# A change to a kernel

A Trainium2 kernel in raw Bass. Each change is traced through the code before it is run; then its result is given, and at the end why.

## The inputs

The reference program's inputs, by name, type and shape:

~~~text
x: float32 [3125, 256]
src: int32 [50000]
dst: int32 [50000]
edge_weight: float32 [50000]
L0_gnn_eps: float32 []
L0_gnn_W1: float32 [256, 512]
L0_gnn_b1: float32 [512]
L0_gnn_g1: float32 [512]
L0_gnn_beta1: float32 [512]
L0_gnn_W2: float32 [512, 1024]
L0_gnn_b2: float32 [1024]
L0_gnn_g2: float32 [1024]
L0_gnn_beta2: float32 [1024]
L0_gnn_W3: float32 [1024, 512]
L0_gnn_b3: float32 [512]
L0_gnn_g3: float32 [512]
L0_gnn_beta3: float32 [512]
L0_gnn_W4: float32 [512, 256]
L0_gnn_b4: float32 [256]
L0_ffn_router_w1: float32 [256, 128]
L0_ffn_router_b1: float32 [128]
L0_ffn_router_w2: float32 [128, 6]
L0_ffn_router_b2: float32 [6]
L0_ffn_expert_w1: float32 [6, 256, 256]
L0_ffn_expert_b1: float32 [6, 256]
L0_ffn_expert_w2: float32 [6, 256, 256]
L0_ffn_expert_b2: float32 [6, 256]
L0_ffn_expert_w3: float32 [6, 256, 256]
L0_ffn_expert_b3: float32 [6, 256]
L1_gnn_kernel: float32 [256, 256]
L1_gnn_bias: float32 [256]
L1_ffn_attention_mask: float32 [8, 1, 1, 128]
L1_ffn_wr: float32 [256, 1]
L1_ffn_br: float32 [1]
L1_ffn_w1: float32 [256, 1024]
L1_ffn_b1: float32 [1024]
L1_ffn_w2: float32 [1024, 256]
L1_ffn_b2: float32 [256]
L2_gnn_W1l: float32 [512, 256]
L2_gnn_b1: float32 [512]
L2_gnn_W1r: float32 [512, 256]
L2_gnn_W2l: float32 [256, 512]
L2_gnn_b2: float32 [256]
L2_gnn_W2r: float32 [256, 512]
L2_ffn_W_gat: float32 [256, 16]
L2_ffn_att_src: float32 [4, 4]
L2_ffn_att_dst: float32 [4, 4]
L2_ffn_b_gat: float32 [16]
L2_ffn_ln_gamma: float32 [16]
L2_ffn_ln_beta: float32 [16]
L2_ffn_W1: float32 [4, 256, 512]
L2_ffn_b1: float32 [4, 512]
L2_ffn_W2: float32 [4, 512, 256]
L2_ffn_b2: float32 [4, 256]
L2_ffn_edge_index: int32 [2, 32768]
L3_gnn_W: float32 [256, 256]
L3_gnn_b: float32 [256]
L3_ffn_gate_w: float32 [256, 16]
L3_ffn_gate_b: float32 [16]
L3_ffn_w1: float32 [16, 256, 512]
L3_ffn_b1: float32 [16, 512]
L3_ffn_w2: float32 [16, 512, 256]
L3_ffn_b2: float32 [16, 256]
L3_ffn_gamma: float32 [256]
L3_ffn_beta: float32 [256]
~~~

## The kernel

This version passes the check below. Parts that the changes do not touch are left out, as marked.

~~~python
from contextlib import ExitStack
import numpy as np
import concourse.bass as bass
import concourse.mybir as mybir
F32 = mybir.dt.float32
I32 = mybir.dt.int32
U32 = mybir.dt.uint32
ALU = mybir.AluOpType
ACT = mybir.ActivationFunctionType
AX = mybir.AxisListType
N = 3125
P = 125
NT = N // P
# ... lines 14 to 46 left out
class Steps:
    def __init__(self, eng, sem):
        self.eng, self.sem, self.n, self.turn = eng, sem, 0, 0
    def done(self, ins):
        ins.then_inc(self.sem, 1)
        self.n += 1
    def then(self, ins):
        self.done(ins)
        self.eng.wait_ge(self.sem, self.turn + self.n)
# ... lines 56 to 58 left out
    def lag(self, ins, behind):
        self.done(ins)
        self.eng.wait_ge(self.sem, self.turn + self.n - behind)
    def all(self):
        self.eng.wait_ge(self.sem, self.turn + self.n)
    def enter(self, i, each):
        self.first, self.each, self.turn = self.n, each, i * each
    def leave(self, turns):
        assert self.n == self.first + self.each, (self.n - self.first, self.each)
        self.n, self.turn = self.first + self.each * turns, 0
# ... lines 69 to 102 left out
    def take(self, *shape, rows=LANES, dtype=None):
        words = int(np.prod(shape))
        assert self.at + words <= self.end, (self.at, words, self.end)
        v = self.t[0:rows, self.at:self.at + words]
        self.at += words
        if dtype is not None:
            v = v.bitcast(dtype)
        if len(shape) == 2:
            v = v.rearrange("p (a b) -> p a b", a=shape[0])
        elif len(shape) == 3:
            v = v.rearrange("p (a b c) -> p a b c", a=shape[0], b=shape[1])
        return v
def over(ap, n):
    return ap.unsqueeze(2).to_broadcast([ap.shape[0], ap.shape[1], n])
def across(ap, n):
    return ap.unsqueeze(1).to_broadcast([ap.shape[0], n, ap.shape[1]])
def constants(nc, ctx, arena):
# ... lines 120 to 122 left out
    c = {
        "ident": sb("ident", [LANES, LANES]),
        "ones": sb("ones", [LANES, LANES]),
        "before": early.take(LANES),
        "after": sb("after", [LANES, LANES]),
        "zeros": arena[:, YT_AT:YT_AT + ZEROS],
        "lane": sb("lane", [LANES, LANES]),
# ... lines 130 to 134 left out
    with Phase(nc, "const") as ph:
        s = ph.sem("set")
        block = ph.block()
        @block.gpsimd
        def _(pool):
            st = Steps(pool, s)
            pool.memset(c["ident"], 0.0).then_inc(s, 1)
            pool.memset(c["ones"], 1.0).then_inc(s, 1)
            pool.memset(c["before"], 0.0).then_inc(s, 1)
            pool.iota(c["lane_i"], pattern=[[1, LANES]], base=0, channel_multiplier=0).then_inc(s, 1)
            pool.iota(c["tile_i"], pattern=[[1, T_MAIN]], base=0, channel_multiplier=0).then_inc(s, 1)
            st.n = 5
            pool.wait_ge(s, 5)
            st.done(pool.affine_select(out=c["ident"], in_=c["ident"], compare_op=ALU.not_equal, fill=1.0,
                                       base=0, pattern=[[-1, LANES]], channel_multiplier=1))
            st.done(pool.affine_select(out=c["before"], in_=c["before"], compare_op=ALU.is_ge, fill=1.0,
                                       base=0, pattern=[[-1, LANES]], channel_multiplier=1))
            st.done(pool.affine_select(out=c["after"], in_=c["ones"], compare_op=ALU.is_ge, fill=0.0,
                                       base=-1, pattern=[[-1, LANES]], channel_multiplier=1))
            pool.wait_ge(s, 8)
        @block.vector
        def _(dve):
            dve.wait_ge(s, 5)
            dve.tensor_copy(c["lane"], c["lane_i"])
            dve.tensor_copy(c["tile"], c["tile_i"])
            dve.memset(c["zeros"], 0.0)
    return c
class Scatter:
    def __init__(self, c, a, parts, n_each, table):
        self.dma, self.table, self.parts, self.n_each = c["pool_dma"], table, parts, n_each
        self.turns, self.at = n_each // STEP, 0
        assert self.turns * STEP == n_each
        self.place(a)
    def place(self, a):
        self.rec = a.take(self.n_each, 4, rows=self.parts)
        self.slot = a.take(self.n_each, rows=self.parts, dtype=I32)
        self.rec_ring = a.take(2, GROUP, 4, rows=self.parts)
        self.slot_ring = a.take(2, GROUP, rows=self.parts, dtype=I32)
    def run(self, ph, pool, turns=None):
        turns = self.turns - self.at if turns is None else turns
        copied = ph.sem("ring_copied")
        counts = ph.sem("ring_turns")
        def turn(i, at, first=False):
            for h in range(2):
                if not first:
                    self.dma.wait(pool, h, at * GROUP)
                of = (at * 2 + h) * GROUP
                pool.tensor_copy(self.rec_ring[:, h, :, :], self.rec[:, bass.ds(of, GROUP), :])
                pool.tensor_copy(self.slot_ring[:, h, :], self.slot[:, bass.ds(of, GROUP)]).then_inc(copied, 1)
                pool.wait_ge(copied, i * 2 + (h + 1))
                pool.sem_inc(counts, 1)
                for j in range(GROUP):
                    pool.indirect_dma_start(
                        self.table,
                        bass.IndirectOffsetOnAxis(ap=self.slot_ring[:, h, j:j + 1].bitcast(U32), axis=0),
                        self.rec_ring[:, h, j, :], None).then_inc(self.dma.sems[h], 16)
        first = 0
        if self.at == 0:
            turn(0, 0, first=True)
            first = 1
        if turns > first:
            with pool.Fori(first, turns) as i:
                turn(i, i + self.at)
        self.at += turns
        if self.at == self.turns:
            for h in range(2):
                self.dma.wait(pool, h, self.turns * GROUP)
                self.dma.finished(h, self.turns * GROUP)
def beside_work(ph, block, job):
    if job is not None:
        @block.gpsimd
        def _(pool):
            job[0].run(ph, pool, job[1])
def bucket_sort(nc, name, c, arena, key, other, weight, parts, tiles, place_scale, scatter, places, spill=None, beside=None,
                clear=None):
    n_each = key.shape[0] // parts
    table, rec, slot_i = scatter.table, scatter.rec, scatter.slot
    a = Arena(arena, X_AT, EARLY_AT)
    key_i = a.take(n_each, rows=parts, dtype=I32)
    oth_i = a.take(n_each, rows=parts, dtype=I32)
    wgt = a.take(n_each, rows=parts)
    key_f = a.take(n_each, rows=parts)
    bucket = a.take(n_each, rows=parts)
# ... lines 218 to 224 stand in the diff
    tiles_of = a.take(NT)
    upto = a.take(NT)
    first = a.take(NT)
    cmp = shared[0:1, 0:NT * tiles].rearrange("p (t b) -> p t b", b=NT)
    place_f = a.take(tiles, rows=1)
    with Phase(nc, name) as ph:
        loaded = ph.sem("edges_loaded")
        step = ph.sem("dve_step")
        counted = ph.sem("counted")
        padded = ph.sem("pads_set")
        table_clear = ph.sem("table_clear")
        slots_ready = ph.sem("slots_ready")
        cleared = ph.sem("clear_done")
        spilled = ph.sem("spilled")
        ps = ph.psum("sums", [LANES, 2, 512])
        block = ph.block()
        @block.sync
        def _(sp):
            view = lambda v: v.rearrange("(p i) -> p i", p=parts)
            sp.dma_start(key_i, view(key)).then_inc(loaded, 16)
            sp.dma_start(oth_i, view(other)).then_inc(loaded, 16)
            if weight is not None:
                sp.dma_start(wgt, view(weight)).then_inc(loaded, 16)
            sp.wait_ge(padded, 1)
            sp.dma_start(table.rearrange("(p t) c -> p (t c)", p=LANES),
                         pads.rearrange("p t c -> p (t c)")).then_inc(table_clear, 16)
            sp.wait_ge(table_clear, 16)
            if clear is not None:
                words = clear.shape[0] * D // LANES
                view = clear.rearrange("(p r) d -> p (r d)", p=LANES)
                for at in range(0, words, ZEROS):
                    sp.dma_start(view[:, at:at + ZEROS], c["zeros"]).then_inc(cleared, 16)
                sp.wait_ge(cleared, 16 * (words // ZEROS))
        @block.vector
        def _(dve):
            st = Steps(dve, step)
            dve.memset(pads, 0.0).then_inc(step, 1)
            st.n = 1
            dve.wait_ge(step, 1)
            dve.memset(pads[:, :, 1], -1.0).then_inc(padded, 1)
            dve.wait_ge(loaded, 32 if weight is None else 48)
            st.then(dve.tensor_copy(key_f, key_i))
            st.then(dve.tensor_scalar(bucket, key_f, -float(P // 2), 1.0 / P, ALU.add, ALU.mult))
            st.then(dve.tensor_scalar_add(bucket, bucket, ROUND))
            st.then(dve.tensor_scalar_add(bucket, bucket, -ROUND))
            st.done(dve.tensor_copy(rec[:, :, 0].bitcast(I32), oth_i))
            st.done(dve.tensor_copy(rec[:, :, 3].bitcast(I32), key_i))
            if weight is None:
                st.done(dve.memset(rec[:, :, 2], 0.0))
# ... lines 274 to 284 stand in the diff
            st.then(dve.tensor_scalar_add(tiles_of, tiles_of, ROUND))
            st.then(dve.tensor_scalar_add(tiles_of, tiles_of, -ROUND))
            st.then(dve.tensor_tensor_scan(upto, c["ones"][:, 0:NT], tiles_of, 0.0, ALU.mult, ALU.add))
# ... lines 288 to 301 stand in the diff
            st.then(dve.tensor_reduce(place_f, cmp, AX.X, ALU.add))
            st.then(dve.tensor_scalar(places, place_f, float(NT - 1), float(place_scale), ALU.min, ALU.mult))
        @block.tensor
        def _(pe):
            pe.wait_ge(step, 1 + 8 + NT)
            pe.matmul(ps[:, 0, 0:NT], c["ones"][0:parts, :], total, start=True, stop=True)
            pe.matmul(ps[:, 1, 0:NT], c["before"][0:parts, :], total, start=True, stop=True).then_inc(counted, 1)
        beside_work(ph, block, beside)
        if spill is None:
            return
        @block.scalar
        def _(act):
            act.wait_ge(slots_ready, 1)
            for to, of in zip(spill, (flat(rec), slot_i)):
                act.dma_start(to, of).then_inc(spilled, 16)
            act.wait_ge(spilled, 32)
def degrees(nc, name, c, a, scatter, degree, beside):
    parts, n_each = scatter.parts, scatter.n_each
    bf16 = mybir.dt.bfloat16
    key = a.take(n_each, rows=parts)
    bucket = a.take(n_each, rows=parts)
    by_target = a.take(2, GROUP * P // 2, rows=parts).bitcast(bf16).rearrange("p h (g c) -> p h g c", g=GROUP)
    by_bucket = a.take(2, GROUP * 13, rows=parts).bitcast(bf16).rearrange("p h (g c) -> p h g c", g=GROUP)
    with Phase(nc, name) as ph:
        step, ready, used = (ph.sem(x) for x in ("dve_step", "group_ready", "group_used"))
        ps = ph.psum("deg", [LANES, 512])
        block = ph.block()
        beside_work(ph, block, beside)
        @block.vector
        def _(dve):
            st = Steps(dve, step)
            st.then(dve.tensor_copy(key, scatter.rec[:, :, 3].bitcast(I32)))
            st.then(dve.tensor_tensor(bucket, key, scatter.rec[:, :, 1], ALU.subtract))
            st.then(dve.tensor_scalar_mul(bucket, bucket, 1.0 / P))
            st.then(dve.tensor_scalar_add(bucket, bucket, ROUND))
            st.then(dve.tensor_scalar_add(bucket, bucket, -ROUND))
            with dve.Fori(0, scatter.turns) as i:
                for h in range(2):
                    dve.wait_ge(used, i * 2 + (h + 1))
                    at = (i * 2 + h) * GROUP
                    dve.tensor_tensor(by_target[:, h, :, :], over(scatter.rec[:, bass.ds(at, GROUP), 1], P),
                                      across(c["lane"][0:parts, 0:P], GROUP), ALU.is_equal)
                    dve.tensor_tensor(by_bucket[:, h, :, 0:NT], over(bucket[:, bass.ds(at, GROUP)], NT),
                                      across(c["lane"][0:parts, 0:NT], GROUP), ALU.is_equal).then_inc(ready, 1)
            dve.wait_ge(used, 2 * scatter.turns + 2)
            st.then(dve.tensor_copy(degree, ps[0:P, 0:NT]))
        @block.tensor
        def _(pe):
            pe.sem_inc(used, 2)
            def turn(i, first=False, final=False):
                for h in range(2):
                    pe.wait_ge(ready, i * 2 + (h + 1))
                    for j in range(GROUP):
                        last = pe.matmul(ps[0:P, 0:NT], by_target[:, h, j, :], by_bucket[:, h, j, 0:NT],
                                         start=(first and h == 0 and j == 0), stop=(final and h == 1 and j == GROUP - 1))
                    last.then_inc(used, 1)
            turn(0, first=True)
            with pe.Fori(1, scatter.turns - 1) as i:
                turn(i)
            turn(scatter.turns - 1, final=True)
def records(view, table):
    return view, table.rearrange("(t p) c -> p t c", p=LANES)
def load(nc, name, loads):
    with Phase(nc, name) as ph:
        s = ph.sem("loaded")
        block = ph.block()
        @block.sync
        def _(sp):
            for to, of in loads:
                sp.dma_start(to, of).then_inc(s, 16)
            sp.wait_ge(s, 16 * len(loads))
def graph_sum(nc, name, c, arena, rows, rec, places, acc, tiles, weighted, bias=None, arrived=(), table=None):
    a = Arena(arena, TMP_AT, REC_AT)
    msg = a.take(RING, GROUP, D)
    hot = a.take(RING, GROUP, P)
    own = a.take(RING, GROUP, 4)
    bodies = tiles // (RING * GROUP)
    with Phase(nc, name) as ph:
        turns = ph.sem("pool_turns")
        idx_ready = [ph.sem(f"idx_ready{h}") for h in range(RING)]
# ... lines 382 to 385 left out
        step = ph.sem("dve_step")
# ... lines 387 to 391 left out
        def _(sp):
            if bias is not None:
                sp.dma_start(bias[0], bias[1].unsqueeze(0).to_broadcast([P, D])).then_inc(bias_loaded, 16)
# ... lines 395 to 403 left out
        def _(act):
            with act.Fori(0, bodies) as i:
                if table is not None:
                    act.wait_ge(loaded, i * 16 + 16)
                for h in range(RING):
                    act.wait_ge(summed, i * QUADS + (2 * h + 2))
                    act.copy(own[:, h, :, :], rec[:, bass.ds((i * RING + h) * GROUP, GROUP), :])\
                       .then_inc(idx_ready[h], 1)
        @block.gpsimd
        def _(pool):
            with pool.Fori(0, bodies) as i:
# ... lines 415 to 423 left out
        def _(pe):
            pe.sem_inc(summed, QUADS)
            with pe.Fori(0, bodies) as i:
                for h in range(RING):
                    pe.wait_ge(hot_ready[h], i + 1)
                    gathered.wait(pe, h, i * GROUP + GROUP)
                    for q in range(2):
                        pe.wait_ge(freed, i * QUADS + (2 * h + q + 1))
                        for j in range(4):
                            t = 4 * q + j
                            last = pe.matmul(ps[0:P, q, j, :], hot[:, h, t, :], msg[:, h, t, :],
# ... lines 435 to 439 left out
        def _(dve):
# ... lines 441 to 447 left out
            def one_hot(i, h):
                dve.wait_ge(summed, i * QUADS + (2 * h + 2))
                dve.wait_ge(idx_ready[h], i + 1)
                if weighted:
                    for j in range(GROUP):
                        hit = dve.tensor_scalar(hot[:, h, j, :], c["lane"][:, 0:P], own[:, h, j, 1:2], own[:, h, j, 2:3],
                                                ALU.is_equal, ALU.mult)
                else:
                    hit = dve.tensor_tensor(hot[:, h, :, :], over(own[:, h, :, 1], P), across(c["lane"][:, 0:P], GROUP),
                                            ALU.is_equal)
                hit.then_inc(hot_ready[h], 1)
            def add_group(i, h):
                _, place = nc.values_load_multi_w_load_instructions(
                    places[0:1, bass.ds((i * RING + h) * GROUP, GROUP)], engines=(mybir.EngineType.DVE,),
                    min_val=0, max_val=(NT - 1) * D)
                for q in range(2):
                    dve.wait_ge(summed, i * QUADS + (QUADS + 2 * h + q + 1))
                    for j in range(4):
                        to = acc[:, bass.ds(place[4 * q + j], D)]
# ... lines 467 to 470 left out
            with dve.Fori(0, bodies - 1) as i:
                st.enter(i, RING * GROUP)
# ... lines 473 to 475 left out
            st.leave(bodies - 1)
# ... lines 477 to 483 left out
def to_features(nc, name, c, arena, y, yt, prepare, table=None, loads=(), roots=None, beside=None, later=(), arrived=(),
                combine=None, product=None):
    with Phase(nc, name) as ph:
        loaded = ph.sem("loaded")
        step = ph.sem("dve_step")
# ... lines 489 to 502 left out
        def _(sp):
            for to, of in loads:
                sp.dma_start(to, of).then_inc(loaded, 16)
            if product is not None:
                w, w_dram, bias, out, out_table = product
                sp.dma_start(w, w_dram.rearrange("(k p) f -> p k f", p=LANES)).then_inc(weights, 16)
                if bias is not None:
                    sp.dma_start(bias[0], bias[1].unsqueeze(0).to_broadcast([P, D])).then_inc(weights, 16)
# ... lines 511 to 536 left out
            def take(first, n):
                for t in range(first, first + n):
                    dve.wait_ge(multiplied, t + 1)
                    of = ps[0:P, 4 + t % 4, 0:D]
                    if bias is None:
                        dve.tensor_copy(out[:, t, :], of).then_inc(taken, 1)
                    else:
                        dve.tensor_tensor(out[:, t, :], bias[0], of, ALU.add).then_inc(taken, 1)
# ... lines 545 to 601 left out
def row_statistics(dve, st, x, stats, mean, root, spare, tiles=range(NT), before=None):
    for t in tiles:
        if before is not None:
            before(t)
        st.done(dve.bn_stats(stats[:, t, :], x[:, t, :]))
    st.all()
# ... lines 608 to 617 left out
def layer_norm(nc, name, c, arena, x, y, yt, table=None, loads=(), beside=None, plus=None, later=(), arrived=(),
               combine=None, a=None, product=None):
# ... lines 620 to 622 left out
    def prepare(dve, st, quad_ready, asked, rooted, take=None):
# ... lines 624 to 645 left out
        for q, (first, n) in enumerate(quads()):
# ... lines 647 to 656 left out
    to_features(nc, name, c, arena, y, yt, prepare, table, loads, roots=root, beside=beside,
                later=later, arrived=arrived, combine=combine, product=product)
def dense(nc, name, products, bias, out, func, stats=None, beside=None):
    m = out.shape[1]
    with Phase(nc, name) as ph:
# ... lines 662 to 674 left out
        def _(pe):
            pe.wait_ge(loaded, 16 * len(products) + 16)
            def chunk(n, at, cols):
                for fo in range(m):
                    pe.wait_ge(free, n * m + (fo + 1))
                    parts = [(rhs, w, k) for rhs, w, _ in products for k in range(w.shape[1])]
                    for i, (rhs, w, k) in enumerate(parts):
                        last = pe.matmul(ps[:, fo, 0:cols], w[:, k, fo * LANES:(fo + 1) * LANES],
                                         rhs[:, k, bass.ds(at, cols)], start=(i == 0), stop=(i == len(parts) - 1))
                    last.then_inc(multiplied, 1)
            with pe.Fori(0, FULL) as n:
# ... lines 686 to 688 left out
        def _(act):
# ... lines 690 to 693 left out
            def chunk(n, at, cols):
                for fo in range(m):
                    act.wait_ge(multiplied, n * m + (fo + 1))
                    act.activation(out[:, fo, bass.ds(at, cols)], ps[:, fo, 0:cols], func,
                                   bias=bias[0][:, fo:fo + 1]).then_inc(free, 1)
            with act.Fori(0, FULL) as n:
# ... lines 700 to 702 left out
        def _(dve):
            if stats is None:
                return
            def chunk(n, at, cols):
                for fo in range(m):
                    dve.wait_ge(free, n * m + (m + fo + 1))
                    dve.bn_stats(stats[:, fo, bass.ds(n * 6, 6)], out[:, fo, bass.ds(at, cols)])
            with dve.Fori(0, FULL) as n:
                chunk(n, n * CHUNK, CHUNK)
            chunk(FULL, FULL * CHUNK, N - FULL * CHUNK)
def batch_norm_elu(nc, name, a, h, stats, gamma, beta, beside=None, later=()):
# ... lines 714 to 717 left out
    with Phase(nc, name) as ph:
        loaded = ph.sem("loaded")
        step = ph.sem("dve_step")
# ... lines 721 to 736 left out
        def _(dve):
            st = Steps(dve, step)
            for f in range(m):
                st.done(dve.bn_aggr(mv[:, f, :], stats[:, f, :]))
# ... lines 741 to 765 left out
def project(nc, name, ht, w, w_dram, out, bias=None, add=False, table=None, arrives={}, later=()):
    with Phase(nc, name) as ph:
# ... lines 768 to 770 left out
        step = ph.sem("dve_step")
# ... lines 772 to 777 left out
        def _(sp):
            sp.dma_start(w, w_dram.rearrange("(k p) f -> p k f", p=LANES)).then_inc(loaded, 16)
            if bias is not None:
                sp.dma_start(bias[0], bias[1].unsqueeze(0).to_broadcast([P, D])).then_inc(loaded, 16)
# ... lines 782 to 816 left out
def experts(nc, name, c, a, yt, target, hidden, last_w, gates, bias_gates, last_b, count, func, beside=None):
# ... lines 818 to 840 left out
    with Phase(nc, name) as ph:
# ... lines 842 to 850 left out
        step = ph.sem("dve_step")
# ... lines 852 to 863 left out
        def _(sp):
            sp.dma_start(lb_sb, last_b).then_inc(small_loaded, 16)
            with sp.Fori(0, turns) as i:
                for h in range(2):
                    e = i * 2 + h
                    sp.wait_ge(multiplied[-1], i * per_turn + (h + 1) * len(pairs))
                    for j, (w, b) in enumerate(hidden):
                        sp.dma_start(w_sb[j][:, h, :, :],
                                     w[bass.ds(e, 1), :, :].rearrange("e (k p) f -> p (e k) f", p=LANES))\
                            .then_inc(loaded[h], 16)
                        with nc.allow_non_contiguous_dma(reason="a column of biases"):
                            sp.dma_start(b_sb[j][:, h, :], b[bass.ds(e, 1), :].rearrange("e (m p) -> p (e m)", p=LANES))\
                                .then_inc(loaded[h], 16)
                    sp.dma_start(wl_sb[:, h, :, :],
                                 last_w[bass.ds(e, 1), :, :].rearrange("e (k p) f -> p (e k) f", p=LANES))\
                        .then_inc(loaded[h], 16)
        @block.tensor
        def _(pe):
# ... lines 882 to 898 left out
            with pe.Fori(0, turns) as i:
# ... lines 900 to 932 left out
        def _(act):
# ... lines 934 to 938 left out
            with act.Fori(0, turns) as i:
# ... lines 940 to 951 left out
        def _(dve):
            st = Steps(dve, step)
            for t in range(NT):
                dve.wait_ge(b_m, t + 1)
                st.done(dve.tensor_tensor(target[:, t, :], target[:, t, :], ps_o[0:P, t % OUT_BANKS, 0, :], ALU.add))
            dve.wait_ge(step, NT)
            dve.sem_inc(added, per_turn)
            with dve.Fori(0, turns) as i:
                dve.wait_ge(added, i * per_turn + per_turn)
                for h in range(2):
                    dve.tensor_copy(gate[:, h, :], gates[:, :, bass.ds(i * 2 + h, 1)].rearrange("p t e -> p (t e)"))\
# ... lines 963 to 973 left out
PAIR_TILE = 256
# ... lines 975 to 979 left out
def send_to_experts(nc, name, c, a, y, one, two, slots, expert_of, table):
# ... lines 981 to 983 left out
    run = a.take(NT, e, rows=P)
    total = a.take(e, rows=P)
    tiles_of, upto, first = a.take(e), a.take(e), a.take(e)
# ... lines 987 to 991 left out
    before = a.take(LANES)
    with Phase(nc, name) as ph:
        step, counted, ready, set_ = (ph.sem(x) for x in ("dve_step", "counted", "slots_ready", "constants_set"))
# ... lines 995 to 999 left out
        def _(dve):
# ... lines 1001 to 1003 left out
            tt_total = dve.tensor_reduce(total, both.rearrange("p t e -> p e t"), AX.X, ALU.add)
# ... lines 1005 to 1009 left out
            st.then(dve.tensor_tensor_scan(upto, c["ones"][:, 0:e], tiles_of, 0.0, ALU.mult, ALU.add))
# ... lines 1011 to 1013 left out
            for x in range(e):
                st.done(dve.tensor_tensor_scan(run[:, :, x], c["ones"][0:P, 0:NT], both[:, :, x], first[0:P, x:x + 1],
                                               ALU.mult, ALU.add))
            st.all()
            for i, pick in enumerate((one, two)):
                st.then(tt(both, pick, run, ALU.mult))
# ... lines 1020 to 1028 left out
        def _(pe):
            pe.wait_ge(totals, 1)
            pe.wait_ge(set_, 4)
            pe.matmul(ps[:, 0, 0:e], c["ones"][0:P, :], total, start=True, stop=True)
            pe.matmul(ps[:, 1, 0:e], before[0:P, :], total, start=True, stop=True).then_inc(counted, 1)
# ... lines 1034 to 1048 left out
def run_experts(nc, name, c, a, table, expert_of, hidden, last, out_table, func):
# ... lines 1050 to 1065 left out
    with Phase(nc, name) as ph:
        weights = [[ph.sem(f"weights{s}_loaded{h}") for h in range(2)] for s in layers]
        last_weights = [ph.sem(f"last_weights_loaded{h}") for h in range(2)]
        rows = [ph.sem(f"rows_loaded{h}") for h in range(2)]
# ... lines 1070 to 1083 left out
        def _(sp):
            def load_rows(t, h):
                sp.dma_start(xs[h], rows_in[bass.ds(t, 1)].rearrange("t p s d -> p (t s) d")).then_inc(rows[h], 16)
            def load_tile(t, h, more=True):
                ex = sp.value_load(expert_of[0:1, bass.ds(t, 1)], min_val=0, max_val=e - 1)
                for s in layers:
# ... lines 1090 to 1092 left out
                    sp.dma_start(w_sb[s][h], w[bass.ds(ex, 1), :, :].rearrange("e (k p) f -> p (e k) f", p=LANES))\
                      .then_inc(weights[s][h], 16)
                    with nc.allow_non_contiguous_dma(reason="a column of biases"):
                        sp.dma_start(b_sb[s][h], b[bass.ds(ex, 1), :].rearrange("e (m p) -> p (e m)", p=LANES))\
# ... lines 1097 to 1102 left out
                sp.dma_start(wl_sb[h], last[0][bass.ds(ex, 1), :, :].rearrange("e (k p) f -> p (e k) f", p=LANES))\
                  .then_inc(last_weights[h], 16)
                sp.dma_start(bl_sb[h], last[1][bass.ds(ex, 1), :].to_broadcast([LANES, D]))\
                  .then_inc(last_weights[h], 16)
            load_rows(0, 0)
            with sp.Fori(0, turns - 1) as i:
# ... lines 1109 to 1113 left out
        def _(pe):
            def turn(t, h):
                pe.wait_ge(rows[h], (t - h) * 8 + 16)
                for s in range(2):
                    for k in range(DK):
                        done = pe.transpose(ps_t[:, k, s * LANES:(s + 1) * LANES], xs[h][:, s, k * LANES:(k + 1) * LANES],
                                            c["ident"])
                done.then_inc(turned, 1)
            def layer(s, t, h):
# ... lines 1123 to 1129 left out
                for m in range(units):
                    pe.wait_ge(hidden_written[s], t * units + (units + m + 1))
                    for k in range(ins[s]):
                        done = pe.matmul(ps_h[s][:, m, 0:PAIR_TILE], w_sb[s][h][:, k, m * LANES:(m + 1) * LANES],
                                         of[:, k, :], start=(k == 0), stop=(k == ins[s] - 1))
                    done.then_inc(multiplied[s], 1)
            def output(t, h):
# ... lines 1137 to 1139 left out
                for s in range(2):
                    for m in range(units):
                        done = pe.matmul(ps_o[:, h, s, :], hid[-1][h][:, m, s * LANES:(s + 1) * LANES], wl_sb[h][:, m, :],
                                         start=(m == 0), stop=(m == units - 1))
                done.then_inc(last_done, 1)
# ... lines 1145 to 1159 left out
            with pe.Fori(1, turns - 1) as i:
# ... lines 1161 to 1166 left out
        def _(act):
# ... lines 1168 to 1185 left out
            with act.Fori(0, turns - 1) as i:
# ... lines 1187 to 1191 left out
        def _(dve):
            dve.sem_inc(written, 2)
            with dve.Fori(0, turns) as i:
# ... lines 1195 to 1201 left out
        def _(pool):
            pool.sem_inc(counts, 2)
            def store(t, h):
                pool.wait_ge(written, t + 3)
                pool.dma_start(rows_out[bass.ds(t, 1)].rearrange("t p s d -> p (t s) d"), res[h])\
# ... lines 1207 to 1209 left out
            with pool.Fori(1, turns) as i:
# ... lines 1211 to 1221 left out
        self.rows = a.take(RING, 2, D, rows=P)
# ... lines 1223 to 1245 left out
def last_norm(nc, name, a, combine, x, y, gamma, beta, out):
# ... lines 1247 to 1249 left out
    with Phase(nc, name) as ph:
        loaded, step, asked, rooted, ready, stored = (
            ph.sem(s) for s in ("loaded", "dve_step", "root_asked", "root_ready", "quad_ready", "stored"))
# ... lines 1253 to 1255 left out
        def _(dve):
# ... lines 1257 to 1259 left out
            def normalize(q, first, n):
# ... lines 1261 to 1263 left out
                for t in range(first, first + n):
                    st.done(dve.tensor_scalar(y[:, t, :], y[:, t, :], mean[:, t:t + 1], root[:, t:t + 1],
                                              ALU.subtract, ALU.mult))
                st.all()
# ... lines 1268 to 1281 left out
        def _(sp):
            sp.dma_start(g, gamma.unsqueeze(0).to_broadcast([P, D])).then_inc(loaded, 16)
            sp.dma_start(b, beta.unsqueeze(0).to_broadcast([P, D])).then_inc(loaded, 16)
# ... lines 1285 to 1290 left out
def best_two(dve, st, c, scores, gates, tmp, asked, answered):
    e = scores.shape[2]
    rank, one, two, rest, m1, m2, exp, total = tmp
    pick = dve.tensor_tensor
    st.then(dve.tensor_scalar(rank, c["lane"][0:P, 0:e], -1.0, float(e), ALU.mult, ALU.add))
    def best(of, out, value):
        st.then(dve.tensor_reduce(value, of, AX.X, ALU.max))
        st.then(pick(out, of, over(value, e), ALU.is_equal))
        st.then(pick(out, out, across(rank, NT), ALU.mult))
        st.then(dve.tensor_reduce(total, out, AX.X, ALU.max))
        st.then(pick(out, out, over(total, e), ALU.is_equal))
# ... lines 1302 to 1306 left out
    st.then(dve.tensor_scalar_add(total, exp, 1.0))
    st.then(dve.reciprocal(total, total))
    st.then(pick(exp, exp, total, ALU.mult))
    if gates is not None:
        st.then(pick(one, one, over(total, e), ALU.mult))
# ... lines 1312 to 1314 left out
    return (a.take(e, rows=P), a.take(NT, e, rows=P), a.take(NT, e, rows=P), a.take(NT, e, rows=P),
            a.take(NT, rows=P), a.take(NT, rows=P), a.take(NT, rows=P), a.take(NT, rows=P))
def router(nc, name, c, a, src_t, w_dram, b_dram, scores, gates=None, softmax=False, picks=None):
# ... lines 1318 to 1321 left out
    top, total = a.take(NT, rows=P), a.take(NT, rows=P)
    tmp = picks or (best_two_places(a, e) if gates is not None else None)
    with Phase(nc, name) as ph:
        loaded = ph.sem("loaded")
        multiplied = ph.sem("multiplied")
        step = ph.sem("dve_step")
# ... lines 1328 to 1335 left out
        def _(sp):
            with nc.allow_non_contiguous_dma(reason="few scores: short rows"):
                sp.dma_start(w, w_dram.rearrange("(k p) e -> p k e", p=LANES)).then_inc(loaded, 16)
            sp.dma_start(b, b_dram.unsqueeze(0).to_broadcast([P, e])).then_inc(loaded, 16)
# ... lines 1340 to 1348 left out
        def _(dve):
# ... lines 1350 to 1353 left out
            if softmax:
# ... lines 1355 to 1357 left out
                st.then(dve.tensor_reduce(total, scores, AX.X, ALU.add))
                st.then(dve.reciprocal(total, total))
                st.then(dve.tensor_tensor(scores, scores, over(total, e), ALU.mult))
# ... lines 1361 to 1370 left out
def choose_half(nc, name, c, a, scores, gate, chosen, beside=None):
    each = a.take(NT, P, rows=P)
    row = a.take(N, rows=P)
# ... lines 1374 to 1376 left out
    with Phase(nc, name) as ph:
# ... lines 1378 to 1380 left out
        step = ph.sem("dve_step")
        ps = ph.psum("row", [LANES, len(quads()), 512])
# ... lines 1383 to 1385 left out
        def _(pe):
            pe.wait_ge(repeated, 1)
            for q, (t, n) in enumerate(quads()):
                for j in range(n):
                    last = pe.transpose(ps[0:P, q, j * P:(j + 1) * P], each[:, t + j, :], c["ident"][0:P, 0:P])
                last.then_inc(turned, 1)
        @block.scalar
        def _(act):
            for q, (t, n) in enumerate(quads()):
                act.wait_ge(turned, q + 1)
                act.copy(row[:, t * P:(t + n) * P], ps[0:P, q, 0:n * P]).then_inc(copied, 1)
        @block.vector
        def _(dve):
            st = Steps(dve, step)
            dve.tensor_copy(each, over(scores, P)).then_inc(repeated, 1)
            st.then(dve.memset(part, 0.0))
            dve.wait_ge(copied, len(quads()))
            for t in range(NT):
                own, lo, hi = scores[:, t:t + 1], t * P, (t + 1) * P
                if t > 0:
                    st.then(dve.tensor_scalar(spare[:, 0:lo], row[:, 0:lo], own, None, ALU.is_ge, ALU.add,
                                              accum_out=part[:, 0, t:t + 1]))
                st.then(dve.tensor_scalar(spare[:, lo:N], row[:, lo:N], own, None, ALU.is_gt, ALU.add,
                                          accum_out=part[:, 1, t:t + 1]))
                st.then(dve.scalar_tensor_tensor(spare[:, lo:hi], row[:, lo:hi], own, c["after"][0:P, 0:P],
                                                 ALU.is_equal, ALU.mult, accum_out=part[:, 2, t:t + 1]))
# ... lines 1412 to 1424 left out
def attention_scores(nc, name, c, arena, src_t, rec, places, w, picks, src_table):
# ... lines 1426 to 1446 left out
    hot = b.take(RING, GROUP, P)
    head = lambda v: v.rearrange("p t (h g) -> p t h g", h=HEADS)
    def node_terms():
        with Phase(nc, name + "_terms") as ph:
# ... lines 1451 to 1456 left out
            def _(sp):
                sp.dma_start(w_sb, w["W_gat"].rearrange("(k p) e -> p k e", p=LANES)).then_inc(loaded, 16)
                for i, n in enumerate(("att_src", "att_dst")):
                    sp.dma_start(att[:, i, :], w[n].rearrange("h g -> (h g)").unsqueeze(0)
                                 .to_broadcast([P, HEADS * GE])).then_inc(loaded, 16)
# ... lines 1462 to 1485 left out
    def maxima():
        z = Arena(arena, masked_at, YT_AT)
        quad = GROUP // 2
        miss = hot
# ... lines 1490 to 1494 left out
        with Phase(nc, name + "_max") as ph:
# ... lines 1496 to 1498 left out
            kept = ph.sem("groups_kept")
# ... lines 1500 to 1508 left out
            def _(pool):
                with pool.Fori(0, bodies) as i:
# ... lines 1511 to 1519 left out
            def _(act):
                def index(g, h):
                    act.copy(idx[:, h, :], rec[:, bass.ds(g * GROUP, GROUP), 0].bitcast(I32))\
# ... lines 1523 to 1526 left out
                def group(i, h, more):
                    g = i * RING + h
                    gathered.wait(act, h, i * GROUP + GROUP)
                    act.copy(edge[:, bass.ds(g * GROUP, GROUP), :], ring[:, h, :, 0:ROW]).then_inc(kept, 1)
# ... lines 1531 to 1540 left out
                    act.wait_ge(kept, g + 1)
# ... lines 1542 to 1545 left out
                with act.Fori(0, bodies - 1) as i:
# ... lines 1547 to 1551 left out
            def _(dve):
                st = Steps(dve, step)
                def mark(i, h):
                    dve.wait_ge(act_masked, i * units + (2 * h + 2))
                    of = rec[:, bass.ds((i * RING + h) * GROUP, GROUP), 1]
                    dve.tensor_tensor(miss[:, h, :, :], over(of, P), across(c["lane"][:, 0:P], GROUP),
# ... lines 1558 to 1569 left out
                def reduce(i, h, q):
                    u = 2 * h + q
                    dve.wait_ge(turned, i * units + (units + u + 1))
                    st.done(dve.tensor_reduce(new[:, q, :, :], ps[0:P, q, :, :].rearrange("p g (x e) -> p g x e", x=HEADS),
                                              AX.X, ALU.max))
                    _, place = nc.values_load_multi_w_load_instructions(
                        places[0:1, bass.ds((i * RING + h) * GROUP + quad * q, quad)],
                        engines=(mybir.EngineType.DVE,), min_val=0, max_val=(NT - 1) * STRIDE)
                    st.all()
                    dve.sem_inc(reduced, 1)
                    for j in range(quad):
                        to = flat(bests[:, j % ACCS, :, :])[:, bass.ds(place[j], HEADS)]
# ... lines 1582 to 1600 left out
                with dve.Fori(0, bodies - 1) as i:
                    st.enter(i, units * (1 + quad))
                    turn(i, True)
                st.leave(bodies - 1)
                turn(bodies - 1, False)
            @block.tensor
            def _(pe):
                pe.sem_inc(turned, units)
                with pe.Fori(0, bodies) as i:
# ... lines 1610 to 1620 left out
    def target_terms():
        rest = Arena(arena, a.at, YT_AT).take(NT, DST_ROW, rows=P)
        with Phase(nc, name + "_targets") as ph:
# ... lines 1624 to 1626 left out
            def _(dve):
                st = Steps(dve, step)
                tt = dve.tensor_tensor
                for x in range(1, ACCS):
                    st.then(tt(best[:, :, 0:HEADS], best[:, :, 0:HEADS], bests[:, x, :, 0:HEADS], ALU.max))
                    st.done(dve.memset(flat(all_sums[:, x, :, :]), 0.0))
# ... lines 1633 to 1641 left out
                st.done(dve.tensor_copy(ident_b, c["ident"]))
# ... lines 1643 to 1655 left out
    def target_rows():
# ... lines 1657 to 1659 left out
        hot_b = bf16(hot.rearrange("p a b c -> p (a b c)")[:, 0:RING * GROUP * P // 2], (RING, GROUP))
        bodies = T_GAT // (RING * GROUP)
        with Phase(nc, name + "_rows") as ph:
# ... lines 1663 to 1671 left out
            def _(dve):
                def one_hot(i, h):
                    dve.wait_ge(turned, i * RING + (h + 1))
                    dve.tensor_tensor(hot_b[:, h, :, :], over(rec[:, bass.ds((i * RING + h) * GROUP, GROUP), 1], P),
                                      across(c["lane"][:, 0:P], GROUP), ALU.is_equal).then_inc(hot_ready, 1)
                def take(i, h):
                    g = i * RING + h
                    dve.wait_ge(multiplied, g + 1)
                    dve.tensor_reduce(edge_dst[:, bass.ds(g * GROUP, GROUP), :],
                                      ps[:, h % 2, 0:GROUP * STRIDE].rearrange("p (g x w) -> p g w x", g=GROUP, x=PARTS),
                                      AX.X, ALU.add).then_inc(taken, 1)
# ... lines 1683 to 1685 left out
                with dve.Fori(0, bodies - 1) as i:
# ... lines 1687 to 1692 left out
            def _(act):
                with act.Fori(0, bodies) as i:
# ... lines 1695 to 1699 left out
            def _(pe):
# ... lines 1701 to 1706 left out
                def multiply(g, h):
                    _, place = nc.values_load_multi_w_load_instructions(
                        places[0:1, bass.ds(g * GROUP, GROUP)], engines=(mybir.EngineType.PE,),
# ... lines 1710 to 1712 left out
                    for j in range(GROUP):
                        last = pe.matmul(ps[:, h % 2, j * STRIDE:(j + 1) * STRIDE], hot_t[:, h % 2, j, :],
                                         flat(target_parts)[:, bass.ds(place[j], STRIDE)], start=True, stop=True)
                    last.then_inc(multiplied, 1)
                turn(0, 0)
                with pe.Fori(0, bodies - 1) as i:
# ... lines 1719 to 1748 left out
    def edge_sums():
        with Phase(nc, name + "_sum") as ph:
# ... lines 1751 to 1757 left out
            def _(dve):
                st = Steps(dve, step)
                st.ahead(ACCS)
                def one_hot(i, h):
                    dve.wait_ge(summed, i * RING + (h + 1))
                    of = rec[:, bass.ds((i * RING + h) * GROUP, GROUP), :]
                    dve.tensor_tensor(hot[:, h, :, :], over(of[:, :, 1], P), across(c["lane"][:, 0:P], GROUP),
                                      ALU.is_equal).then_inc(hot_ready, 1)
                def load_places(i, h):
                    return nc.values_load_multi_w_load_instructions(
                        places[0:1, bass.ds((i * RING + h) * GROUP, GROUP)],
                        engines=(mybir.EngineType.DVE,), min_val=0, max_val=(NT - 1) * STRIDE)[1]
                def add_group(i, h, place):
                    dve.wait_ge(summed, i * RING + (RING + h + 1))
                    for j in range(GROUP):
                        to = flat(all_sums[:, j % ACCS, :, :])[:, bass.ds(place[j], ROW)]
                        st.lag(dve.tensor_tensor(to, to, ps[0:P, h, j * ROW:(j + 1) * ROW], ALU.add), ACCS - 1)
                    st.all()
                for h in range(RING):
                    one_hot(0, h)
                with dve.Fori(0, bodies - 1) as i:
                    st.enter(i, RING * GROUP)
# ... lines 1780 to 1785 left out
                st.leave(bodies - 1)
# ... lines 1787 to 1789 left out
            def _(pe):
                pe.sem_inc(summed, RING)
                with pe.Fori(0, bodies) as i:
                    for h in range(RING):
                        pe.wait_ge(hot_ready, i * RING + (h + 1))
                        for j in range(GROUP):
                            last = pe.matmul(ps[0:P, h, j * ROW:(j + 1) * ROW], hot[:, h, j, :],
                                             edge[:, bass.ds((i * RING + h) * GROUP + j, 1), :]
                                             .rearrange("p a b -> p (a b)"), start=True, stop=True)
                        last.then_inc(summed, 1)
    def finish():
# ... lines 1801 to 1808 left out
        with Phase(nc, name + "_norm") as ph:
# ... lines 1810 to 1813 left out
            def _(sp):
                for i, n in enumerate(("b_gat", "ln_gamma", "ln_beta")):
                    sp.dma_start(par[:, i, :], w[n].unsqueeze(0).to_broadcast([P, k])).then_inc(loaded, 16)
# ... lines 1817 to 1857 left out
def residual_layers(nc, w, out):
# ... lines 1859 to 1863 left out
    rows = [dram(f"rows{i}", (N, D)) for i in range(5)]
# ... lines 1865 to 1867 left out
    with ExitStack() as ctx:
        arena = ctx.enter_context(nc.sbuf_tensor("arena", [LANES, ARENA], F32))[:, :]
# ... lines 1870 to 1887 left out
        def node(at, rows=P):
# ... lines 1889 to 1896 left out
        layer_norm(nc, "L0g_norm", c, arena, x, y, None, rows[0],
                   loads=[(x, x_view), (eps1, w["L0_gnn_eps"].unsqueeze(0).to_broadcast([P, 1]))],
# ... lines 1899 to 2031 left out
        step = ph.sem("dve_step")
# ... lines 2033 to 2058 left out
~~~

## The check

Each version is built for the chip and then run in the instruction-level simulator with its race detector on. The run must end, and the outputs must be finite and agree with the reference within bounds. A version can fail by a data race, a semaphore race, a deadlock, NaN or inf, wrong values, a read of memory that it has not written, or a refusal by the build. The simulator fills memory that was never written with NaN and refuses most reads of bytes that still belong to an earlier tile.

## Change 1, to the kernel above

~~~diff
--- before.py
+++ after.py
@@ -218,7 +218,7 @@
     slot_f = a.take(n_each, rows=parts)
     shared = a.take(NT * max(n_each, tiles))
     hot = shared[0:parts, 0:NT * n_each].rearrange("p (b i) -> p b i", b=NT)
-    run = a.take(2, n_each, rows=parts)
+    run = a.take(3, n_each, rows=parts)
     pads = a.take(tiles, 4)
     total = a.take(NT, rows=parts)
     count = a.take(NT)
@@ -274,11 +274,9 @@
             else:
                 st.done(dve.tensor_copy(rec[:, :, 2], wgt))
             st.done(dve.scalar_tensor_tensor(rec[:, :, 1], bucket, -float(P), key_f, ALU.mult, ALU.add))
-            with dve.Fori(0, NT) as b:
-                dve.tensor_scalar(hot[:, bass.ds(b, 1), :].rearrange("p a i -> p (a i)"), bucket,
-                                  c["lane"][0:parts, bass.ds(b, 1)], None, ALU.is_equal, ALU.add,
-                                  accum_out=total[:, bass.ds(b, 1)]).then_inc(step, 1)
-            st.n += NT
+            for b in range(NT):
+                st.done(dve.tensor_scalar(hot[:, b, :], bucket, c["lane"][0:parts, b:b + 1], None,
+                                          ALU.is_equal, ALU.add, accum_out=total[:, b:b + 1]))
             dve.wait_ge(counted, 1)
             st.then(dve.tensor_copy(count, ps[:, 0, 0:NT]))
             st.then(dve.tensor_scalar(tiles_of, count, LANES / 2 - 0.5, 1.0 / LANES, ALU.add, ALU.mult))
@@ -288,14 +286,21 @@
             st.then(dve.tensor_tensor(first, upto, tiles_of, ALU.subtract))
             st.then(dve.tensor_scalar(first, first, float(LANES), -1.0, ALU.mult, ALU.add))
             st.then(dve.tensor_tensor(first[0:parts], first[0:parts], ps[0:parts, 1, 0:NT], ALU.add))
-            each = 2
-            with dve.Fori(0, NT) as b:
-                st.enter(b, each)
-                row = hot[:, bass.ds(b, 1), :].rearrange("p a i -> p (a i)")
-                st.then(dve.tensor_tensor_scan(run[:, 0, :], c["ones"][0:parts, 0:1].to_broadcast([parts, n_each]),
-                                               row, first[0:parts, bass.ds(b, 1)], ALU.mult, ALU.add))
-                st.then(dve.tensor_tensor(row, row, run[:, 0, :], ALU.mult))
-            st.leave(NT)
+            numbered, kept = {}, {}
+            def number(b):
+                if b >= 3:
+                    dve.wait_ge(step, kept[b - 3])
+                st.done(dve.tensor_tensor_scan(run[:, b % 3, :], c["ones"][0:parts, 0:1].to_broadcast([parts, n_each]),
+                                               hot[:, b, :], first[0:parts, b:b + 1], ALU.mult, ALU.add))
+                numbered[b] = st.n
+            number(0)
+            for b in range(NT):
+                if b + 1 < NT:
+                    number(b + 1)
+                dve.wait_ge(step, numbered[b])
+                st.done(dve.tensor_tensor(hot[:, b, :], hot[:, b, :], run[:, b % 3, :], ALU.mult))
+                kept[b] = st.n
+            st.all()
             st.then(dve.tensor_reduce(slot_f, hot.rearrange("p b i -> p i b"), AX.X, ALU.add))
             dve.tensor_copy(slot_i, slot_f).then_inc(slots_ready, 1)
             st.then(dve.tensor_tensor(cmp, across(upto[0:1], tiles), over(c["tile"][0:1, 0:tiles], NT), ALU.is_le))
~~~

### Trace

1. The hunks in diff order.
   - Hunk 1: `run = a.take(3, n_each, rows=parts)` replaces a take of 2. It adds `n_each` words per partition and shifts `pads`, `total`, `count`, `tiles_of`, `upto`, `first` and `place_f` upward.
   - Hunk 2: the `dve.Fori` histogram loop is unrolled in Python. It touches `hot`, `total`, `bucket`, `c["lane"]` and the semaphore `step`, and drops `st.n += NT`.
   - Hunk 3: the numbering loop is unrolled and skewed by one. Scan b+1 is issued before multiply b, `run` rotates through three rows, and explicit waits on `step` replace `st.then`, `st.enter` and `st.leave`.

2. Space for hunk 1. `take` asserts `self.at + words <= self.end` against `EARLY_AT`. The growth is one row of `n_each` words. `X_AT`, `EARLY_AT` and the edge counts stand in lines left out, so the total cannot be formed. An overrun would stop at that assert rather than overwrite `c["before"]`, which comes from `early`. Nothing printed shows an overrun, so a small uncertainty remains.

3. Does the shift move a buffer away from its users? Every shifted name is a local view, and each access goes through that name. `pads` is set by the two memsets before `sp.wait_ge(padded, 1)`. `total` is written by the histogram, and `count`, `tiles_of`, `upto` and `first` are written later in the chain. Nothing relies on bytes under an old address in the printed text.

4. The count of `step` in hunk 2. The `pads` memset gives 1, and four `then` calls (`key_f`, `bucket`, two roundings) give 5. Three `done` calls on `rec` columns 0, 3 and 2 give 8, and column 1 gives 9. The unrolled loop calls `st.done` 25 times: b = 0 reaches 10, b = 12 reaches 22, b = 24 reaches 34. `pe.wait_ge(step, 1 + 8 + NT)` asks for 34. The removed `st.n += NT` is matched by the `self.n += 1` inside `done`, so nothing is counted twice.

5. Reads in hunk 2. `bucket` is final after a `then` at 5, whose wait covers all four steps. `c["lane"]` is written in the `const` phase. `hot[:, b, :]` is `[parts, n_each]`, the shape the old rearranged slice had, and `total[:, b:b + 1]` and `c["lane"][0:parts, b:b + 1]` are `[parts, 1]`. Each trip writes its own `hot` row and its own `total` column, so no two trips conflict without waits. The scalar and accumulator forms are unchanged, and all operands start at partition 0 in SBUF.

6. Are the histogram results complete before use? PE waits for 34, then increments `counted`, and `dve.wait_ge(counted, 1)` follows. `total` is complete for both matmuls, and every `hot` row is complete for the later scans, since DVE waits on PE, which waited on all 34. `first` gets its last write from a `then`, so its value has landed before any scan reads it as initial value.

7. Values in hunk 3. Let s be `st.n` on entry, with `st.turn` 0: no `enter` is left in this block, and `Steps` starts it at 0. The issue order gives:
   - scan 0: s+1 (`numbered[0]`)
   - scan 1: s+2
   - wait s+1, multiply 0: s+3 (`kept[0]`)
   - scan 2: s+4; wait s+2; multiply 1: s+5 (`kept[1]`)
   - scan 3: waits `kept[0]` = s+3, gives s+6; wait s+4; multiply 2: s+7

   A middle trip is b = 12: scan 13 waits `kept[10]` = s+23 and gives s+26, then wait `numbered[12]` = s+24 and multiply 12 gives s+27. At b = 24 no scan is issued, the wait is `numbered[24]` = s+48, and multiply 24 gives s+50. `st.all()` waits for s+50. The old loop also added 2 × 25 = 50, so later values are the same.

8. Are the dictionary keys present? `number(b + 1)` in trip b reads `kept[b - 2]`, set two trips earlier, so no key is missing. The awaited values all belong to instructions already issued earlier on DVE, so no wait waits on something behind it.

9. Does a wait name the right completion when a later increment is in flight? When multiply 0 waits for s+1, scan 1 is also outstanding. Could scan 1 raise `step` to s+1 while scan 0 is still writing? The Trainium skill describes VectorE's queue as strict FIFO, and both increments come from that one engine, so the s+1st comes from scan 0. The passing code's `st.lag(..., ACCS - 1)` in `edge_sums` leaves later increments outstanding in the same way. Only DVE increments `step`.

10. Visibility of data. The skill warns that the drain does not make a same-engine read-after-write safe without a semaphore. Multiply b reads `run[:, b % 3, :]` behind `numbered[b]`, which is scan b's own increment, so the needed semaphore is there.

11. Reuse of `run`. Scan 3 overwrites row 0, read by multiply 0, behind `kept[0]`. This wait is needed, since the previous one reached only s+2. Scan 24 overwrites row 0, last read by multiply 21, behind `kept[21]`. Scans b+1 and b+2 use other rows than multiply b. The closing line is `dve.wait_ge(step, kept[b - 3])`.

12. In-place `hot`. Multiply b writes the row that scan b read. Scan b is complete by `numbered[b]`, and scan b+1 reads the next row. The reduction over all of `hot` follows `st.all()`. `cmp` shares bytes with `hot`, and its write follows the `then` on that reduction.

13. Weighing. The histogram keeps its count of 34, the skewed loop keeps 50 increments, and every read or overwrite of `run` and `hot` has a wait on the instruction it depends on. The riskiest access is scan b overwriting `run[:, b % 3, :]`, closed by the wait on `kept[b - 3]`. What remains is the unformed space total and the detector's view of waits with later increments in flight. The forecast is a pass.

Verdict before the run: it passes the check (chance of passing: 90 in 100).

### Result

The version passed the check.

## Why change 1 passed

A near version failed with a data race:

~~~text
RaceCondition: Single-core race (core 0)
WRITE(arena) without proper synchronization with prior op READ(arena) which is DVE instruction #49, but this WRITE is only synchronized with DVE instructions through #47.
Prior Instruction I-157 : DVE TensorTensor wait:S[sort_dst_dve_step]>=43 out=[dt.float32@arena_set+27850:[[50450, 125], [1, 400]]] in=[dt.float32@arena_set+27850:[[50450, 125], [1, 400]], dt.float32@arena_set+38250:[[50450, 125], [1, 400]]] op=AluOpType.mult  update:S[sort_dst_dve_step]++1
[cut]
~~~

From that version to this one:

~~~diff
--- before.py
+++ after.py
@@ -219,5 +219,5 @@
     shared = a.take(NT * max(n_each, tiles))
     hot = shared[0:parts, 0:NT * n_each].rearrange("p (b i) -> p b i", b=NT)
-    run = a.take(2, n_each, rows=parts)
+    run = a.take(3, n_each, rows=parts)
     pads = a.take(tiles, 4)
     total = a.take(NT, rows=parts)
@@ -287,13 +287,18 @@
             st.then(dve.tensor_scalar(first, first, float(LANES), -1.0, ALU.mult, ALU.add))
             st.then(dve.tensor_tensor(first[0:parts], first[0:parts], ps[0:parts, 1, 0:NT], ALU.add))
+            numbered, kept = {}, {}
             def number(b):
-                st.done(dve.tensor_tensor_scan(run[:, b % 2, :], c["ones"][0:parts, 0:1].to_broadcast([parts, n_each]),
+                if b >= 3:
+                    dve.wait_ge(step, kept[b - 3])
+                st.done(dve.tensor_tensor_scan(run[:, b % 3, :], c["ones"][0:parts, 0:1].to_broadcast([parts, n_each]),
                                                hot[:, b, :], first[0:parts, b:b + 1], ALU.mult, ALU.add))
+                numbered[b] = st.n
             number(0)
             for b in range(NT):
                 if b + 1 < NT:
                     number(b + 1)
-                dve.wait_ge(step, st.n - (b + 1 < NT))
-                st.done(dve.tensor_tensor(hot[:, b, :], hot[:, b, :], run[:, b % 2, :], ALU.mult))
+                dve.wait_ge(step, numbered[b])
+                st.done(dve.tensor_tensor(hot[:, b, :], hot[:, b, :], run[:, b % 3, :], ALU.mult))
+                kept[b] = st.n
             st.all()
             st.then(dve.tensor_reduce(slot_f, hot.rearrange("p b i -> p i b"), AX.X, ALU.add))
~~~

The easiest place to break is the reuse of a `run` row: a scan overwrites what an earlier multiply still reads. Here `dve.wait_ge(step, kept[b - 3])` precedes each scan from b = 3 on, with `run[:, b % 3, :]`. On entry `step` stands at 34 + 8 = 42, so scan 0 is 43, scan 1 is 44, multiply 0 is 45, scan 2 is 46 and multiply 1 is 47. Scan 3, back in row 0, first waits for 45.

The near version had two rows and no such wait. Its multiply 0 waited for `step` at 43, as the message's TensorTensor does, and reads a second input at +38250. The next write to that row is scan 2, likely the write whose description is cut. The newest wait before it was still 43, scan 0. The message fits: the read is DVE instruction #49, the write is synchronized only through #47, two instructions earlier, as 45 is to 43.

The deciding rule comes from the message: the detector counts DVE issue order as no ordering between a read and a later overwrite on the same engine; a wait or an explicit drain must cover the reader.

On a chip. No chip run of this version is shown, and a pass in the simulator leaves that open.

The trace in hindsight. The forecast was right, and by the right cause. Step 11 decided it: the wait on `kept[0]`, s + 3 = 45, is needed because the earlier wait reached only s + 2, which is 44. That is the gap that the near version left open. Recounted with s = 42: multiply 12 is 69, scan 24 is 90 and multiply 24 is 92, which agree with step 7.

Step 2 left the space total open because `X_AT` and `EARLY_AT` lie in left-out lines; the build's acceptance settles it. Step 9 took increment order from VectorE's strict FIFO queue; the pass shows that the detector accepts those waits with later increments in flight.

To carry over. When a loop on one engine is skewed so that the next producer is issued before the current consumer, check for each reused buffer row that a wait or an explicit drain covers the last reader, and not only the producer, before the overwrite.
